# Fusing per-channel-group and per-bank steps of the first phase into single instructions over paired PSUM banks, with the semaphore counts to match

A Trainium2 kernel in raw Bass, reviewed for correctness before it was run.

## The reference

~~~python
import numpy as np
import jax
import jax.numpy as jnp
def _softmax(x, axis=-1):
    return jax.nn.softmax(x, axis=axis)
def _gelu(x):
    return jax.nn.gelu(x, approximate=True)
def _silu(x):
    return jax.nn.silu(x)
def _sigmoid(x):
    return jax.nn.sigmoid(x)
def _layernorm(x, axis=-1, eps=1e-05):
    m = jnp.mean(x, axis=axis, keepdims=True)
    v = jnp.var(x, axis=axis, keepdims=True)
    return (x - m) / jnp.sqrt(v + eps)
def _scatter_add(tgt, idx, src, axis=0):
    return tgt.at[idx].add(src)
def _segment_sum(src, seg, n):
    return jax.ops.segment_sum(src, seg, n)
kernel_name = 'mk_xattn_ffn_d1_seqx_r8_c8794e'
def setup_inputs(seed: int=0):
    np.random.seed(seed)
    _w = jnp.asarray
    def _rec_inputs():
        import jax
        import jax.numpy as jnp
        _rk = jax.random.key(seed)
        x = 0.0001212 + 1 * jax.random.normal(jax.random.fold_in(_rk, 1), (64, 64, 256), jnp.float32)
        _lenS = 64 - jax.random.randint(jax.random.fold_in(_rk, 7), (64,), 0, max(1, 64 // 4) + 1, jnp.int32)
        _lenS2 = 64 - jax.random.randint(jax.random.fold_in(_rk, 8), (64,), 0, max(1, 64 // 4) + 1, jnp.int32)
        _ctx_2048P = jax.random.normal(jax.random.fold_in(_rk, 11), (64, 16, 256), jnp.float32)
        _ctx_2048c = jax.random.dirichlet(jax.random.fold_in(_rk, 511), 0.3 * jnp.ones((16,), jnp.float32), (64, 64))
        _ctx_2048t = jnp.einsum('bsk,bkd->bsd', _ctx_2048c, _ctx_2048P)
        _ctx_2048t = _ctx_2048t * jax.lax.rsqrt(jnp.mean(jnp.square(_ctx_2048t)) + 1e-12) * 0.953939
        ctx_2048 = 0.000173663 + 1.0001 * (_ctx_2048t + 0.3 * jax.random.normal(jax.random.fold_in(_rk, 611), (64, 64, 256), jnp.float32))
        return (x, ctx_2048)
    x, ctx_2048 = _rec_inputs()
    def _L0_xattn_setup():
        import jax, jax.numpy as jnp
        import numpy as np
        B_DIM, T_DIM, C_DIM = (16, 128, 256)
        def _wkv(w, u, k, v):
            Bn, Tn, Cn = k.shape
            NEG_INF = jnp.float32(-1e+38)
            def step(carry, kv_t):
                p, q, o = carry
                kt, vt = kv_t
                no = jnp.maximum(o, u + kt)
                A = jnp.exp(o - no)
                E = jnp.exp(u + kt - no)
                y = (A * p + E * vt) / (A * q + E)
                no2 = jnp.maximum(w + o, kt)
                A2 = jnp.exp(w + o - no2)
                E2 = jnp.exp(kt - no2)
                return ((A2 * p + E2 * vt, A2 * q + E2, no2), y)
            init = (jnp.zeros((Bn, Cn), k.dtype), jnp.zeros((Bn, Cn), k.dtype), jnp.full((Bn, Cn), NEG_INF, k.dtype))
            kT = jnp.moveaxis(k, 1, 0)
            vT = jnp.moveaxis(v, 1, 0)
            _, yT = jax.lax.scan(step, init, (kT, vT))
            return jnp.moveaxis(yT, 0, 1)
        key = jax.random.key(seed)
        k1, k2, k3, k4 = jax.random.split(key, 4)
        w = -jnp.exp(jax.random.normal(k1, (C_DIM,), jnp.float32))
        u = jax.random.normal(k2, (C_DIM,), jnp.float32)
        k = jax.random.normal(k3, (B_DIM, T_DIM, C_DIM), jnp.float32)
        v = jax.random.normal(k4, (B_DIM, T_DIM, C_DIM), jnp.float32)
        return {'B': B_DIM, 'T': T_DIM, 'C': C_DIM, 'w': w, 'u': u, 'k': k, 'v': v}
    _L0_xattn_all = _L0_xattn_setup()
    _L0_xattn_in = {k: v for k, v in _L0_xattn_all.items() if k in ('w', 'u')}
    del _L0_xattn_all
    def _L0_ffn_setup():
        import jax, jax.numpy as jnp
        import numpy as np
        B, S, H, I, E = (2, 256, 256, 176, 8)
        TOP_K = 2
        key = jax.random.key(seed)
        k0, k1, k2, k3, k4 = jax.random.split(key, 5)
        scale = float(np.sqrt(2.0 / (H + I)))
        return {'hidden_states': jax.random.normal(k0, (B, S, H), dtype=jnp.float32), 'router_w': jax.random.normal(k1, (E, H), dtype=jnp.float32) * H ** (-0.5), 'gate_w': jax.random.normal(k2, (E, I, H), dtype=jnp.float32) * scale, 'up_w': jax.random.normal(k3, (E, I, H), dtype=jnp.float32) * scale, 'down_w': jax.random.normal(k4, (E, H, I), dtype=jnp.float32) * scale}
    _L0_ffn_all = _L0_ffn_setup()
    _L0_ffn_in = {k: v for k, v in _L0_ffn_all.items() if k in ('router_w', 'gate_w', 'up_w', 'down_w')}
    del _L0_ffn_all
    return {'x': x, 'ctx_2048': ctx_2048, 'L0_xattn_w': _L0_xattn_in['w'], 'L0_xattn_u': _L0_xattn_in['u'], 'L0_ffn_router_w': _L0_ffn_in['router_w'], 'L0_ffn_gate_w': _L0_ffn_in['gate_w'], 'L0_ffn_up_w': _L0_ffn_in['up_w'], 'L0_ffn_down_w': _L0_ffn_in['down_w']}
def reference(x, ctx_2048, L0_xattn_w, L0_xattn_u, L0_ffn_router_w, L0_ffn_gate_w, L0_ffn_up_w, L0_ffn_down_w):
    import jax
    import jax.numpy as jnp
    def _L0_xattn_ref(B, T, C, w, u, k, v):
        import jax, jax.numpy as jnp
        import numpy as np
        B_DIM, T_DIM, C_DIM = (16, 128, 256)
        def _wkv(w, u, k, v):
            Bn, Tn, Cn = k.shape
            NEG_INF = jnp.float32(-1e+38)
            def step(carry, kv_t):
                p, q, o = carry
                kt, vt = kv_t
                no = jnp.maximum(o, u + kt)
                A = jnp.exp(o - no)
                E = jnp.exp(u + kt - no)
                y = (A * p + E * vt) / (A * q + E)
                no2 = jnp.maximum(w + o, kt)
                A2 = jnp.exp(w + o - no2)
                E2 = jnp.exp(kt - no2)
                return ((A2 * p + E2 * vt, A2 * q + E2, no2), y)
            init = (jnp.zeros((Bn, Cn), k.dtype), jnp.zeros((Bn, Cn), k.dtype), jnp.full((Bn, Cn), NEG_INF, k.dtype))
            kT = jnp.moveaxis(k, 1, 0)
            vT = jnp.moveaxis(v, 1, 0)
            _, yT = jax.lax.scan(step, init, (kT, vT))
            return jnp.moveaxis(yT, 0, 1)
        return _wkv(w, u, k, v)
    def _L0_ffn_ref(hidden_states, router_w, gate_w, up_w, down_w):
        import jax, jax.numpy as jnp
        import numpy as np
        B, S, H, I, E = (2, 256, 256, 176, 8)
        TOP_K = 2
        b, s, h = hidden_states.shape
        e = router_w.shape[0]
        x = hidden_states.reshape(-1, h)
        logits = jnp.einsum('th,eh->te', x, router_w)
        top_vals, top_idx = jax.lax.top_k(logits, TOP_K)
        top_w = jax.nn.softmax(top_vals, axis=-1)
        expert = top_idx[:, 0]
        weight = top_w[:, 0]
        gate = jnp.einsum('th,eih->eti', x, gate_w)
        up = jnp.einsum('th,eih->eti', x, up_w)
        act = jax.nn.silu(gate) * up
        out_e = jnp.einsum('eti,ehi->eth', act, down_w)
        combine = jax.nn.one_hot(expert, e, dtype=x.dtype) * weight[:, None]
        out = jnp.einsum('eth,te->th', out_e, combine)
        return out.reshape(b, s, h)
    x = x + _L0_xattn_ref(64, 64, 256, L0_xattn_w, L0_xattn_u, _layernorm(x, axis=-1), ctx_2048)
    x = x + _L0_ffn_ref(_layernorm(x, axis=-1), L0_ffn_router_w, L0_ffn_gate_w, L0_ffn_up_w, L0_ffn_down_w)
    return x
_drawn_inputs = setup_inputs
def setup_inputs(seed=0):
    import zlib
    import numpy as np
    out = dict(_drawn_inputs(seed))
    spreads = {}
    factors = {}
    for name, (base, spread) in spreads.items():
        noise = np.random.default_rng([zlib.crc32(name.encode()), seed]).standard_normal(out[name].shape)
        drawn = base * np.exp(spread * noise) if base else spread * noise
        out[name] = jnp.asarray(drawn.astype(out[name].dtype))
    for name, factor in factors.items():
        out[name] = (out[name] * factor).astype(out[name].dtype)
    return out
~~~

## The kernel before

This version passed the check below.

Parts that the change does not touch are left out, as marked.

~~~python
from contextlib import ExitStack
import numpy as np
import concourse.bass as bass
from concourse import mybir
P = 128
B, T, C = 64, 64, 256
TOK = B * T
G = C // P
NB = 512
BLOCKS = TOK // NB
JT = NB // P
SEQ = NB // T
NT = TOK // P
E, I = 8, 176
IH = I // 2
BITS = 3
TILES = (TOK + E * (P - 1)) // P
ROUNDS = (TILES + 3) // 4
ROW = C + 4
MEAN, RSTD, GAP = C, C + 1, C + 2
PAD_ID = 2 * TOK
EPS = 1e-5
U_MAX = 56.0
F32, BF16, I32, U32 = mybir.dt.float32, mybir.dt.bfloat16, mybir.dt.int32, mybir.dt.uint32
ALU = mybir.AluOpType
ACT = mybir.ActivationFunctionType
AX = mybir.AxisListType
K_ID, K_LT, K_IOTA, K_E8, K_TILE, K_P, K_EPS, K_ONE, K_POW = 0, 128, 256, 384, 392, 424, 425, 426, 427
K_ALL = 431
def constants():
# ... lines 31 to 40 left out
    k[:, K_POW:K_POW + 4] = 8.0 ** np.arange(4)
    return k
def build(nc, x, x_t, ctx_t, w, u, router, gate_up_t, down_t, consts, out):
    ctx = ExitStack()
    with ctx:
        def sb(name, shape, dt=F32):
            return ctx.enter_context(nc.sbuf_tensor(name, shape, dt))
        def sem(name):
            return ctx.enter_context(nc.semaphore(name))
        def sems(name, n):
            return [sem(f"{name}{k}") for k in range(n)]
        def wait(eng, s, value):
            if not (isinstance(value, int) and value <= 0):
                eng.wait_ge(s, value)
        scratch = nc.dram_tensor("x2_rows", (TOK, ROW), F32, kind="Internal").ap()
        kc = sb("kc", [P, K_ALL])
        ident = kc[:, K_ID:K_ID + P]
        wgu = sb("wgu", [P, G, E, 2 * I])
        wdn = sb("wdn", [IH, 2, E, C])
        wu = sb("wu", [P, 2, G])
        bonus = sb("bonus", [P, G])
        down_by = sb("down_by", [P, G])
        exp_w = sb("exp_w", [P, G])
        exp_u = sb("exp_u", [P, G])
        shrink = sb("shrink", [P, G])
        diag = sb("diag", [P, G, P])
        rw = sb("rw", [E, C])
        rsum = sb("rsum", [E, 1])
        rmean = sb("rmean", [E, 1])
        rwc = sb("rwc", [E, C])
        rwt = sb("rwt", [P, G, E])
        def two(name, shape, dt=F32):
            return [sb(f"{name}{h}", shape, dt) for h in range(2)]
        pool_w = JT * C
        assert TILES * ROW <= 10 * pool_w and G * NB == pool_w
        shared = sb("shared", [P, 10 * pool_w])
        xg = shared[:, 0:TILES * ROW].rearrange("p (n c) -> p n c", c=ROW)
        def pair(n, inner):
            return [shared[:, k * pool_w:(k + 1) * pool_w].rearrange("p (a b) -> p a b", b=inner)
                    for k in (2 * n, 2 * n + 1)]
        xr = pair(0, C)
        xn = pair(1, C)
        xt = pair(2, NB)
        vt = pair(3, NB)
        ek = pair(4, NB)
        eb = two("eb", [P, G, NB])
        ev = two("ev", [P, G, NB])
        sk = two("sk", [P, G, NB])
        sv = two("sv", [P, G, NB])
        decay = two("decay", [P, NB])
        yt = two("yt", [P, G, NB])
        x2t = two("x2t", [P, G, NB])
        row = two("row", [P, JT, ROW])
        six1 = two("six1", [P, JT, 6])
        mv1 = two("mv1", [P, JT, 2])
        lnv1 = two("lnv1", [P, JT])
        rstd1 = two("rstd1", [P, JT])
        nmr1 = two("nmr1", [P, JT])
        six2 = two("six2", [P, JT, 6])
        lnv2 = two("lnv2", [P, JT])
        top = two("top", [P, JT, 8])
        gap = two("gap", [P, JT])
        logit = sb("logit", [P, NT, E])
        best = sb("best", [P, NT])
# ... lines 105 to 140 left out
        def four(name, shape, dt=F32):
            return [sb(f"{name}{k}", shape, dt) for k in range(4)]
        ng = four("ng", [P, C])
        ngt = four("ngt", [P, G, P])
        sg = four("sg", [P, I])
        hh = four("hh", [P, I])
        hht = four("hht", [IH, 2, P])
        th = four("th", [P, 1])
        wt = four("wt", [P, 1])
        ob = four("ob", [P, C])
        bank = [ctx.enter_context(nc.psum_tensor(f"bank{n}", [P, 512], F32)) for n in range(8)]
        kt_ps, num_ps = bank[0:2], bank[4:6]
        rows_ps = [bank[n][:, :].rearrange("p (j c) -> p j c", j=2) for n in (2, 6)]
        logit_ps = bank[7][:, 0:JT * E].rearrange("p (j e) -> p j e", e=E)
        rwt_ps = bank[7][:, 0:G * E].rearrange("p (g e) -> p g e", e=E)
        rank_ps = bank[0][:, 0:E * NT].rearrange("p (e i) -> p e i", e=E)
        tot_ps = bank[1][:, 0:E * NT].rearrange("p (e i) -> p e i", e=E)
        id_ps = bank[2][:, 0:2 * TILES]
        ngt_ps, gu_ps, hht_ps, o_ps = bank[0:2], bank[2:4], bank[4:6], bank[6:8]
        const_in, wu_in, rw_in, wgu_in, wdn_in = (sem(n) for n in (
            "const_in", "wu_in", "rw_in", "wgu_in", "wdn_in"))
        fills_ready, decay_ready = (sem(n) for n in ("fills_ready", "decay_ready"))
        setup_v, exp_wu_ready, diag_ready, rwt_tr, rwt_ready = (sem(n) for n in (
            "setup_v", "exp_wu_ready", "diag_ready", "rwt_tr", "rwt_ready"))
        x_in, xt_in, v_in, rows_out = (sems(n, 2) for n in ("x_in", "xt_in", "v_in", "rows_out"))
        six1_ready, mv1_ready, lnv1_ready, rstd1_ready, nmr1_ready, xn_ready = (sems(n, 2) for n in (
            "six1_ready", "mv1_ready", "lnv1_ready", "rstd1_ready", "nmr1_ready", "xn_ready"))
        kt_ready, ek_ready, eb_ready, ev_ready, sv_ready, sk_ready = (sems(n, 2) for n in (
            "kt_ready", "ek_ready", "eb_ready", "ev_ready", "sv_ready", "sk_ready"))
        den_ready, num_ready, lnd_ready, rd_ready, y0_ready, y_ready, x2t_ready = (sems(n, 2) for n in (
            "den_ready", "num_ready", "lnd_ready", "rd_ready", "y0_ready", "y_ready", "x2t_ready"))
        rows_ready, rows_read, logit_ready, logit_read = (sems(n, 2) for n in (
            "rows_ready", "rows_read", "logit_ready", "logit_read"))
        six2_ready, mv2_ready, lnv2_ready, rstd2_ready, gap_ready, row_ready = (sems(n, 2) for n in (
            "six2_ready", "mv2_ready", "lnv2_ready", "rstd2_ready", "gap_ready", "row_ready"))
# ... lines 176 to 186 left out
        def back(t, n, slots):
            i, k = t
            k -= n
            while k < 0:
                k += slots
                i = i - 1
            return i, k
        def rows_of(t):
            i, k = t
            return xg[:, bass.ds(4 * i + k, 1), :].rearrange("p o c -> p (o c)")
        def ahead2(t):
            i, h = t
            return (i, 1) if h == 0 else (i + 1, 0)
        def ahead(t, n):
            i, k = t
            return (i, k + n) if k + n < 4 else (i + 1, k + n - 4)
        def run(eng, step, first, loop, last, slots):
            if loop is None:
                for s in range(first, last):
                    step((s // slots, s % slots), s)
                return
            for s in range(first, loop[0] * slots):
                step((s // slots, s % slots), s)
# ... lines 210 to 214 left out
        LO_DVE, LO_ACT = ((0, 10), (10, 20)), ((20, 26), (26, 32))
        def lo_args(a, b):
            part = [P, b - a, P]
            return (at_lo[:, a:b, :], iota_b[:, :].unsqueeze(1).to_broadcast(part),
                    lo_b[:, a:b].unsqueeze(2).to_broadcast(part))
        LAG = 4
        STEPS = BLOCKS + LAG
        LOOP1 = None
        LOOP3 = (1, TILES // 4)
        def active(s, lag):
            return s is None or 0 <= s - lag < BLOCKS
        def live(s, ahead):
            return s is None or 0 <= s + ahead < TILES
        x_v = x.rearrange("(b j p) c -> p b j c", j=JT, p=P)
        xt_v = x_t.rearrange("(g p) (b n) -> p b g n", p=P, n=NB)
        ct_v = ctx_t.rearrange("(g p) (b n) -> p b g n", p=P, n=NB)
        sc_v = scratch.rearrange("(b j p) c -> p b j c", j=JT, p=P)
        def by_seq(a):
            return a.rearrange("p (s t) -> p s t", t=T)
        blk = ctx.enter_context(nc.Block())
        @blk.sync
        def _(sp):
            def load_rows(t):
                i, h = t
                wait(sp, xn_ready[h], i)
                sp.dma_start(xr[h][:, :, :], x_v[:, 2 * i + h]).then_inc(x_in[h], 16)
            def load_ctx(t):
                i, h = t
                wait(sp, ev_ready[h], 2 * i)
                wait(sp, y0_ready[h], i)
                sp.dma_start(vt[h][:, :, :], ct_v[:, 2 * i + h]).then_inc(v_in[h], 16)
# ... lines 246 to 252 left out
            def store(t):
                i, h = t
                wait(sp, row_ready[h], i + 1)
                sp.dma_start(sc_v[:, 2 * i + h], row[h][:, :, :]).then_inc(rows_out[h], 16)
            def step(t, s):
                if active(s, -1):
# ... lines 259 to 268 left out
            run(sp, step, 0, LOOP1, STEPS, 2)
            for k in range(4):
                wait(sp, put_out[k], 16 * len(range(k, TILES, 4)))
        @blk.gpsimd
        def _(pool):
            def weigh(t):
                i, h = t
                wait(pool, v_in[h], 16 * (i + 1))
                wait(pool, num_ready[h], 2 * i)
                for g in range(G):
                    wait(pool, ek_ready[h], 2 * i + g + 1)
                    nc.gpsimd.tensor_tensor(ev[h][:, g, :], ek[h][:, g, :], vt[h][:, g, :],
                                            ALU.mult).then_inc(ev_ready[h], 1)
            def residual(t):
                i, h = t
                wait(pool, xt_in[h], 16 * (i + 1))
                wait(pool, y0_ready[h], i + 1)
                wait(pool, rows_ready[h], 2 * i)
                wait(pool, logit_ready[h], i)
                for g in range(G if 2 * i + h < BLOCKS - 1 else 1):
                    wait(pool, y_ready[h], 2 * i + g + 1)
                    nc.gpsimd.tensor_tensor(x2t[h][:, g, :], yt[h][:, g, :], xt[h][:, g, :],
                                            ALU.add).then_inc(x2t_ready[h], 1)
            def denominator(t):
                i, h = t
                for g in range(G):
                    wait(pool, eb_ready[h], 2 * i + g + 1)
                    wait(pool, sk_ready[h], 2 * i + g + 1)
                    now = by_seq(eb[h][:, g, :])[:, :, 1:T]
                    nc.gpsimd.tensor_tensor(now, now, by_seq(sk[h][:, g, :])[:, :, 0:T - 1], ALU.add)\
                        .then_inc(den_ready[h], 1)
            def step(t, s):
                if active(s, 2):
                    denominator(back(t, 2, 2))
                if active(s, 1):
                    weigh(back(t, 1, 2))
                if active(s, 2):
                    residual(back(t, 2, 2))
            nc.gpsimd.memset(same_e[:, :, 1:NT], 1.0)
            nc.gpsimd.memset(same_e[:, :, 0:1], 0.0)
            for g in range(G):
                nc.gpsimd.memset(decay[g][:, :], 0.0)
            nc.gpsimd.memset(one_b[:, :], 1.0)
            nc.gpsimd.memset(ones8[:, :], 1.0)
            nc.gpsimd.memset(expert_f[:, :], 0.0)
            nc.gpsimd.memset(row[0][:, :, GAP:ROW], 0.0)
            nc.gpsimd.memset(row[1][:, :, GAP:ROW], 0.0).then_inc(fills_ready, 1)
            run(pool, step, 0, LOOP1, STEPS, 2)
            pool.wait_ge(lo_ready, 1)
            for a, b in LO_ACT:
                nc.gpsimd.tensor_tensor(*lo_args(a, b), ALU.subtract).then_inc(off_lo_ready, 1)
            for h in range(2):
                wait(pool, rows_out[h], 16 * (BLOCKS // 2))
            pool.wait_ge(table_ready, 1)
            def gather(n):
                wait(pool, ng_ready[n % 4], n // 4)
                pool.indirect_dma_start(
                    out=xg[:, n, :], out_offset=None, in_=scratch,
                    in_offset=bass.IndirectOffsetOnAxis(ap=get_id[:, n:n + 1], axis=0)).then_inc(xg_in[n % 4], 16)
            def scatter(n):
                wait(pool, ob_ready[n % 4], n // 4 + 1)
                pool.indirect_dma_start(
                    out=out, out_offset=bass.IndirectOffsetOnAxis(ap=put_id[:, n:n + 1], axis=0),
                    in_=ob[n % 4][:, :], in_offset=None, bounds_check=TOK - 1, oob_is_err=False)\
                    .then_inc(put_out[n % 4], 16)
            LEAD = 7
# ... lines 335 to 341 left out
        def _(act):
            act.dma_start(kc[:, :], consts).then_inc(const_in, 16)
            act.dma_start(wu[:, 0, :], w).then_inc(wu_in, 16)
            act.dma_start(wu[:, 1, :], u).then_inc(wu_in, 16)
            act.dma_start(rw[:, :], router).then_inc(rw_in, 16)
            nc.scalar.preload_act_table_set("natural_log_exp_and_others")
            def evacuate(t):
                i, h = t
                wait(act, rows_out[h], 16 * i)
                for q in range(2):
                    wait(act, rows_ready[h], 2 * i + q + 1)
                    nc.scalar.activation(row[h][:, 2 * q:2 * q + 2, 0:C], rows_ps[q], ACT.Copy).then_inc(rows_read[h], 1)
            def ln2(t):
                i, h = t
                wait(act, mv2_ready[h], i + 1)
                nc.scalar.activation(lnv2[h][:, :], row[h][:, :, RSTD], ACT.Ln, bias=kc[:, K_EPS:K_EPS + 1])\
                    .then_inc(lnv2_ready[h], 1)
                wait(act, lnv2_ready[h], i + 1)
                nc.scalar.activation(row[h][:, :, RSTD], lnv2[h][:, :], ACT.Exp, scale=-0.5).then_inc(rstd2_ready[h], 1)
            def exp_k(t):
                i, h = t
                wait(act, ev_ready[h], 2 * i)
                wait(act, sk_ready[h], 2 * i)
                for g in range(G):
                    wait(act, kt_ready[h], 2 * i + g + 1)
                    nc.scalar.activation(ek[h][:, g, :], kt_ps[g][:, :], ACT.Exp).then_inc(ek_ready[h], 1)
            def exp_ku(t):
                i, h = t
                wait(act, y_ready[h], 2 * i)
                for g in range(G):
                    nc.scalar.activation(eb[h][:, g, :], kt_ps[g][:, :], ACT.Exp, bias=bonus[:, g:g + 1])\
                        .then_inc(eb_ready[h], 1)
            def invert(t, g):
                i, h = t
                wait(act, den_ready[h], 2 * i + g + 1)
                now = by_seq(eb[h][:, g, :])[:, :, 1:T]
                nc.scalar.activation(now, now, ACT.Ln, scale=shrink[:, g:g + 1]).then_inc(lnd_ready[h], 1)
                wait(act, lnd_ready[h], 2 * i + g + 1)
                nc.scalar.activation(now, now, ACT.Exp, bias=down_by[:, g:g + 1], scale=-1.0).then_inc(rd_ready[h], 1)
            def start_y(t):
                i, h = t
                wait(act, v_in[h], 16 * (i + 1))
                wait(act, x2t_ready[h], 2 * i)
                nc.scalar.activation(yt[h][:, :, 0:NB:T], vt[h][:, :, 0:NB:T], ACT.Copy).then_inc(y0_ready[h], 1)
            def exp_wu():
                act.wait_ge(wu_in, 32)
                act.wait_ge(setup_v, 2)
                nc.scalar.activation(exp_w[:, :], wu[:, 0, :], ACT.Exp)
                nc.scalar.activation(shrink[:, :], down_by[:, :], ACT.Exp)
                nc.scalar.activation(exp_u[:, :], bonus[:, :], ACT.Exp).then_inc(exp_wu_ready, 1)
            def ln1(t):
                i, h = t
                wait(act, mv1_ready[h], i + 1)
                nc.scalar.activation(lnv1[h][:, :], mv1[h][:, :, 1], ACT.Ln, bias=kc[:, K_EPS:K_EPS + 1])\
                    .then_inc(lnv1_ready[h], 1)
                wait(act, lnv1_ready[h], i + 1)
                nc.scalar.activation(rstd1[h][:, :], lnv1[h][:, :], ACT.Exp, scale=-0.5).then_inc(rstd1_ready[h], 1)
            def normalise(t):
                i, h = t
                wait(act, x_in[h], 16 * (i + 1))
                wait(act, nmr1_ready[h], i + 1)
                wait(act, kt_ready[h], 2 * i)
                for j in range(JT):
                    last = nc.scalar.activation(xn[h][:, j, :], xr[h][:, j, :], ACT.Identity,
                                                bias=nmr1[h][:, j:j + 1], scale=rstd1[h][:, j:j + 1])
                last.then_inc(xn_ready[h], 1)
            def step(t, s):
                if active(s, 1):
                    exp_k(back(t, 1, 2))
                if active(s, 2):
                    invert(back(t, 2, 2), 0)
# ... lines 413 to 434 left out
            act.wait_ge(at_hi_ready, 1)
            nc.scalar.activation(num_hi[:, :, 1, :], at_hi[:, :, :], ACT.Copy, scale=kc[:, K_P:K_P + 1])\
                .then_inc(num_hi_ready, 1)
            for c, (a, b) in enumerate(LO_ACT):
                act.wait_ge(off_lo_ready, c + 1)
                nc.scalar.activation(at_lo[:, a:b, :], at_lo[:, a:b, :], ACT.Square).then_inc(off_sq_ready, 1)
                act.wait_ge(off_sq_ready, c + 1)
                nc.scalar.activation(at_lo[:, a:b, :], at_lo[:, a:b, :], ACT.Relu, bias=kc[:, K_ONE:K_ONE + 1], scale=-1.0)\
                    .then_inc(at_lo_act, 1)
            def evacuate3(t):
# ... lines 445 to 447 left out
                nc.scalar.activation(ngt[k][:, :, :], ngt_ps[k % 2][:, 0:G * P].rearrange("p (g n) -> p g n", g=G),
                                     ACT.Copy).then_inc(ngt_ready[k], 1)
            def silu(t):
                i, k = t
# ... lines 452 to 464 left out
            run(act, step3, 0, LOOP3, TILES, 4)
        @blk.tensor
        def _(pe):
            pe.wait_ge(const_in, 16)
            def router_to_channels():
                pe.wait_ge(rwt_tr, 1)
                for g in range(G):
                    last = nc.tensor.transpose(rwt_ps[:, g, :], rwc[:, g * P:(g + 1) * P], kc[0:E, K_ID:K_ID + E])
                last.then_inc(rwt_tr, 1)
            def rows(t):
                i, h = t
                pi, ph = back(t, 1, 2)
                wait(pe, x2t_ready[h], 2 * i + 2)
                wait(pe, logit_read[ph], pi + 1)
                for j in range(JT):
                    for g in range(G):
                        last = nc.tensor.matmul(logit_ps[:, j, :], x2t[h][:, g, j * P:(j + 1) * P], rwt[:, g, :],
                                                start=(g == 0), stop=(g == G - 1))
                last.then_inc(logit_ready[h], 1)
                for q in range(2):
                    wait(pe, rows_read[ph], 2 * pi + q + 1)
                    for j in range(2):
                        cols = slice((2 * q + j) * P, (2 * q + j + 1) * P)
                        for g in range(G):
                            last = nc.tensor.transpose(rows_ps[q][:, j, g * P:(g + 1) * P], x2t[h][:, g, cols], ident)
                    last.then_inc(rows_ready[h], 1)
            def read_out(t):
                i, h = t
                pi, ph = back(t, 1, 2)
                for g in range(G):
                    wait(pe, sv_ready[h], 2 * i + g + 1)
                    wait(pe, y_ready[ph], 2 * pi + g + 1)
                    nc.tensor.matmul(num_ps[g][:, :], diag[:, g, :], ev[h][:, g, :], start=True, stop=False)
                    nc.tensor.matmul(by_seq(num_ps[g][:, :])[:, :, 1:T], ident,
                                     by_seq(sv[h][:, g, :])[:, :, 0:T - 1],
                                     start=False, stop=True).then_inc(num_ready[h], 1)
            def to_channels(t):
                i, h = t
                pi, ph = back(t, 1, 2)
                wait(pe, xn_ready[h], i + 1)
                for g in range(G):
                    wait(pe, eb_ready[ph], 2 * pi + g + 1)
                    for j in range(JT):
                        last = nc.tensor.transpose(kt_ps[g][:, j * P:(j + 1) * P], xn[h][:, j, g * P:(g + 1) * P], ident)
                    last.then_inc(kt_ready[h], 1)
            def step(t, s):
                if active(s, 2):
                    read_out(back(t, 2, 2))
                if active(s, 3):
                    rows(back(t, 3, 2))
                if active(s, 0):
                    to_channels(t)
            run(pe, step, 0, LOOP1, 2, 2)
            router_to_channels()
# ... lines 519 to 522 left out
            pe.wait_ge(hot_ready, 2)
            nc.tensor.matmul(bank[0][:, 0:E * NT], lt_b[:, :], hot[:, :, :].rearrange("p e i -> p (e i)"), start=True, stop=True)
            nc.tensor.matmul(bank[1][:, 0:E * NT], one_b[:, :], hot[:, :, :].rearrange("p e i -> p (e i)"),
                             start=True, stop=True).then_inc(rank_ready, 1)
            pe.wait_ge(num_hi_ready, 2)
            chunks = [(LO_DVE[0], at_lo_dve, 1), (LO_ACT[0], at_lo_act, 1), (LO_DVE[1], at_lo_dve, 2),
                      (LO_ACT[1], at_lo_act, 2)]
            for c, ((a, b), ready, count) in enumerate(chunks):
                pe.wait_ge(ready, count)
                for n in range(a, b):
                    last = nc.tensor.matmul(id_ps, at_lo[:, n, :], num_hi[:, n, :, :].rearrange("p a t -> p (a t)"),
                                            start=(c == 0 and n == a), stop=(c == 3 and n == b - 1))
            last.then_inc(id_ready, 1)
# ... lines 536 to 540 left out
            def transpose_x(t):
# ... lines 542 to 545 left out
                for g in range(G):
                    last = nc.tensor.transpose(ngt_ps[k % 2][:, g * P:(g + 1) * P], ng[k][:, g * P:(g + 1) * P], ident)
                last.then_inc(ngt_tr[k], 1)
            def round_experts(i):
                packed = nc.values_load(word[0:1, bass.ds(i, 1)], engines=[mybir.EngineType.PE], min_val=0,
                                        max_val=(1 << 5 * BITS) - 1,
                                        skip_runtime_bounds_check_because="five sums of E - 1 comparisons")
                return [(packed >> BITS * k) & (E - 1) for k in range(5)]
            def offsets(t, s):
                k = t[1]
# ... lines 556 to 558 left out
            def gate_up(t, at):
# ... lines 560 to 563 left out
                for g in range(G):
                    last = nc.tensor.matmul(gu_ps[k % 2][:, 0:2 * I], ngt[k][:, g, :],
                                            wgu_flat[:, g, bass.ds(at, 2 * I)],
                                            start=(g == 0), stop=(g == G - 1))
                last.then_inc(gu_ready[k], 1)
            def transpose_h(t):
# ... lines 570 to 573 left out
                for a in range(2):
                    last = nc.tensor.transpose(hht_ps[k % 2][0:IH, a * P:(a + 1) * P], hh[k][:, a * IH:(a + 1) * IH], ident)
                last.then_inc(hht_tr[k], 1)
            def down(t, at):
# ... lines 578 to 581 left out
                for a in range(2):
                    last = nc.tensor.matmul(o_ps[k % 2][:, 0:C], hht[k][:, a, :],
                                            wdn_flat[:, a, bass.ds(at, C)],
                                            start=(a == 0), stop=(a == 1))
# ... lines 586 to 603 left out
        def _(dve):
            vec = nc.vector
            def setup_bonus():
                dve.wait_ge(wu_in, 32)
                vec.tensor_scalar_min(bonus[:, :], wu[:, 1, :], U_MAX).then_inc(setup_v, 1)
                dve.wait_ge(setup_v, 1)
                vec.tensor_scalar(down_by[:, :], bonus[:, :], -1.0, 0.0, ALU.mult, ALU.min).then_inc(setup_v, 1)
            def setup_decay():
                dve.wait_ge(fills_ready, 1)
                dve.wait_ge(exp_wu_ready, 1)
                for g in range(G):
                    last = vec.tensor_copy(by_seq(decay[g][:, :])[:, :, 1:T],
                                           exp_w[:, g:g + 1].unsqueeze(2).to_broadcast([P, SEQ, T - 1]))
                last.then_inc(decay_ready, 1)
            def setup_router():
                dve.wait_ge(rw_in, 16)
                vec.reduce_sum(rsum[:, :], rw[:, :], AX.X).then_inc(setup_v, 1)
                for g in range(G):
                    last = vec.tensor_scalar_mul(diag[:, g, :], ident, exp_u[:, g:g + 1])
                last.then_inc(diag_ready, 1)
                dve.wait_ge(setup_v, 3)
# ... lines 625 to 630 left out
            def keep_router():
                dve.wait_ge(rwt_tr, 2)
                vec.tensor_copy(rwt[:, :, :], rwt_ps).then_inc(rwt_ready, 1)
            def stats1(t):
                i, h = t
                wait(dve, x_in[h], 16 * (i + 1))
                wait(dve, xn_ready[h], i)
                for j in range(JT):
                    last = vec.bn_stats(six1[h][:, j, :], xr[h][:, j, :])
                last.then_inc(six1_ready[h], 1)
                wait_apart(dve, six1_ready[h], i + 1)
                for j in range(JT):
                    last = vec.bn_aggr(mv1[h][:, j, :], six1[h][:, j, :])
                last.then_inc(mv1_ready[h], 1)
            def shift1(t):
                i, h = t
                wait(dve, rstd1_ready[h], i + 1)
                vec.scalar_tensor_tensor(out=nmr1[h][:, :], in0=mv1[h][:, :, 0], scalar=-1.0, in1=rstd1[h][:, :],
                                         op0=ALU.mult, op1=ALU.mult).then_inc(nmr1_ready[h], 1)
            def scans(t):
                i, h = t
                wait(dve, num_ready[h], 2 * i)
                wait(dve, den_ready[h], 2 * i)
                for state, data, ready, done in ((sk, ek, ek_ready, sk_ready), (sv, ev, ev_ready, sv_ready)):
                    for g in range(G):
                        wait(dve, ready[h], 2 * i + g + 1)
                        vec.tensor_tensor_scan(state[h][:, g, :], decay[g][:, :], data[h][:, g, :], 0.0,
                                               ALU.mult, ALU.add).then_inc(done[h], 1)
            def divide(t):
                i, h = t
                wait(dve, x2t_ready[h], 2 * i)
                for g in range(G):
                    wait(dve, num_ready[h], 2 * i + g + 1)
                    wait(dve, rd_ready[h], 2 * i + g + 1)
                    vec.tensor_tensor(by_seq(yt[h][:, g, :])[:, :, 1:T], by_seq(num_ps[g][:, :])[:, :, 1:T],
                                      by_seq(eb[h][:, g, :])[:, :, 1:T], ALU.mult).then_inc(y_ready[h], 1)
            def add_last(t):
                i, h = t
                wait(dve, xt_in[h], 16 * (i + 1))
                wait(dve, y0_ready[h], i + 1)
                wait(dve, rows_ready[h], 2 * i)
                wait(dve, logit_ready[h], i)
                wait(dve, y_ready[h], 2 * i + G)
                vec.tensor_tensor(x2t[h][:, 1, :], yt[h][:, 1, :], xt[h][:, 1, :], ALU.add).then_inc(x2t_ready[h], 1)
            def keep_logits(t):
                i, h = t
                wait(dve, rows_out[h], 16 * i)
                wait(dve, logit_ready[h], i + 1)
                vec.tensor_copy(logit[:, bass.ds((2 * i + h) * JT, JT), :], logit_ps)
                for j in range(JT):
                    last = vec.max(top[h][:, j, :], logit_ps[:, j, :])
                last.then_inc(logit_read[h], 1)
            def stats2(t):
                i, h = t
                for j in range(JT):
                    if j % 2 == 0:
                        wait(dve, rows_read[h], 2 * i + j // 2 + 1)
                    last = vec.bn_stats(six2[h][:, j, :], row[h][:, j, 0:C])
                last.then_inc(six2_ready[h], 1)
                wait(dve, logit_read[h], i + 1)
                vec.tensor_sub(gap[h][:, :], top[h][:, :, 0], top[h][:, :, 1]).then_inc(gap_ready[h], 1)
                wait_apart(dve, six2_ready[h], i + 1)
                for j in range(JT):
                    last = vec.bn_aggr(row[h][:, j, MEAN:RSTD + 1], six2[h][:, j, :])
                last.then_inc(mv2_ready[h], 1)
            def scale_gap(t):
                i, h = t
                wait(dve, rstd2_ready[h], i + 1)
                wait(dve, gap_ready[h], i + 1)
                vec.tensor_tensor(row[h][:, :, GAP], gap[h][:, :], row[h][:, :, RSTD], ALU.mult)\
                    .then_inc(row_ready[h], 1)
            def step(t, s):
# ... lines 703 to 726 left out
            add_last(final)
            done = [0]
            def link(ins):
                done[0] += 1
                ins.then_inc(route_v, 1)
                dve.wait_ge(route_v, done[0])
            def first_best(a, b):
                wide = [P, b - a, E]
                e8 = kc[:, K_E8:K_E8 + E].unsqueeze(1).to_broadcast(wide)
                link(vec.tensor_reduce(best[:, a:b], logit[:, a:b, :], AX.X, ALU.max))
                link(vec.tensor_tensor(is_best[:, a:b, :], logit[:, a:b, :], best[:, a:b].unsqueeze(2).to_broadcast(wide),
                                       ALU.is_ge))
                link(vec.tensor_tensor(cand[:, a:b, :], is_best[:, a:b, :], e8, ALU.mult))
                link(vec.tensor_reduce(first[:, a:b], cand[:, a:b, :], AX.X, ALU.min))
                vec.tensor_tensor(hot[:, :, a:b].rearrange("p e i -> p i e"), e8,
# ... lines 742 to 745 left out
            dve.wait_ge(logit_read[1], BLOCKS // 2 - 1)
            first_best(0, NT - JT)
            keep_logits(final)
            dve.wait_ge(logit_read[1], BLOCKS // 2)
            first_best(NT - JT, NT)
            stats2(late)
            stats2(final)
            dve.wait_ge(rank_ready, 1)
            dve.wait_ge(hot_ready, 2)
            link(vec.tensor_tensor_scan(upto[:, :, :].rearrange("p e i -> p (e i)"), same_e[:, :, :].rearrange("p e i -> p (e i)"),
                                        bank[1][:, 0:E * NT], 0.0, ALU.mult, ALU.add))
            link(vec.tensor_scalar_add(cnt_i[:, :], upto[:, :, NT - 1], float(P - 1)))
            link(vec.tensor_single_scalar(nt_i[:, :], cnt_i[:, :], 7, ALU.arith_shift_right))
            link(vec.tensor_copy(nt_f[:, :], nt_i[:, :]))
            link(vec.tensor_tensor_scan(end_f[:, :], ones8[:, :], nt_f[:, :], 0.0, ALU.mult, ALU.add))
            vec.tensor_tensor(before[:, :, :], upto[:, :, :], tot_ps, ALU.subtract)
            link(vec.tensor_sub(base[:, :], end_f[:, :], nt_f[:, :]))
            scale_gap(late)
            scale_gap(final)
            link(vec.tensor_tensor(slot3[:, :, :], before[:, :, :], rank_ps, ALU.add))
            link(vec.scalar_tensor_tensor(out=before[:, :, :], in0=base[:, :].unsqueeze(2).to_broadcast([P, E, NT]),
                                          scalar=float(P), in1=slot3[:, :, :], op0=ALU.mult, op1=ALU.add))
# ... lines 768 to 778 left out
            vec.tensor_tensor(num_hi[:, :, 0, :], at_hi[:, :, :],
                              tile_b[:, :].unsqueeze(2).to_broadcast(per_tile), ALU.mult).then_inc(num_hi_ready, 1)
            dve.wait_ge(lo_ready, 1)
            for a, b in LO_DVE:
# ... lines 783 to 795 left out
            vec.scalar_tensor_tensor(out=word[:, :], in0=expert_f[:, 4:4 * ROUNDS + 4:4], scalar=float(1 << 4 * BITS),
                                     in1=word_f[:, :], op0=ALU.mult, op1=ALU.add).then_inc(word_ready, 1)
            def normalise3(t):
                i, k = t
# ... lines 800 to 802 left out
                vec.tensor_scalar(ng[k][:, :], xt_[:, 0:C], xt_[:, MEAN:MEAN + 1], xt_[:, RSTD:RSTD + 1],
                                  ALU.subtract, ALU.mult).then_inc(ng_ready[k], 1)
            def hidden(t):
                i, k = t
                wait(dve, sg_ready[k], i + 1)
                wait(dve, hht_tr[k], i)
                vec.tensor_tensor(hh[k][:, :], gu_ps[k % 2][:, I:2 * I], sg[k][:, :], ALU.mult).then_inc(hh_ready[k], 1)
                wait(dve, th_ready[k], i + 1)
                vec.tensor_scalar(wt[k][:, :], th[k][:, :], 0.5, 0.5, ALU.mult, ALU.add).then_inc(wt_ready[k], 1)
            def evacuate_h(t):
                i, k = t
# ... lines 814 to 817 left out
            def finish(t):
# ... lines 819 to 822 left out
                vec.scalar_tensor_tensor(out=ob[k][:, :], in0=o_ps[k % 2][:, 0:C], scalar=wt[k][:, 0:1],
                                         in1=rows_of(t)[:, 0:C], op0=ALU.mult, op1=ALU.add).then_inc(ob_ready[k], 1)
            def step3(t, s):
                if live(s, 3):
# ... lines 827 to 835 left out
def kernel(x, ctx_2048, L0_xattn_w, L0_xattn_u, L0_ffn_router_w, L0_ffn_gate_w, L0_ffn_up_w, L0_ffn_down_w):
# ... lines 837 to 854 left out
    args = [nc.dram_tensor(n, a.shape, mybir.dt.from_np(a.dtype), kind="ExternalInput").ap() for n, a in arrays.items()]
    out = nc.dram_tensor("out", (TOK, C), F32, kind="ExternalOutput").ap()
# ... lines 857 to 860 left out
~~~

## The change

The first phase issued several instructions once per channel group or PSUM bank. The change allocates PSUM as four two-bank tensors, so that ScalarE can take one `Exp` over both key banks and one `Copy` over both row banks. It also stores `decay` as one `[P, G, NB]` tensor, so that one VectorE scan covers both groups, with the zero at each sequence start resetting the state across the group boundary. Semaphores whose producer now runs once per block step by one instead of two, and the waits are restated accordingly, which saves fixed per-instruction cost.

~~~diff
--- before.py
+++ after.py
@@ -86,9 +86,9 @@
         eb = two("eb", [P, G, NB])
         ev = two("ev", [P, G, NB])
         sk = two("sk", [P, G, NB])
         sv = two("sv", [P, G, NB])
-        decay = two("decay", [P, NB])
+        decay = sb("decay", [P, G, NB])
         yt = two("yt", [P, G, NB])
         x2t = two("x2t", [P, G, NB])
         row = two("row", [P, JT, ROW])
         six1 = two("six1", [P, JT, 6])
@@ -147,13 +147,14 @@
         hht = four("hht", [IH, 2, P])
         th = four("th", [P, 1])
         wt = four("wt", [P, 1])
         ob = four("ob", [P, C])
-        bank = [ctx.enter_context(nc.psum_tensor(f"bank{n}", [P, 512], F32)) for n in range(8)]
-        kt_ps, num_ps = bank[0:2], bank[4:6]
-        rows_ps = [bank[n][:, :].rearrange("p (j c) -> p j c", j=2) for n in (2, 6)]
-        logit_ps = bank[7][:, 0:JT * E].rearrange("p (j e) -> p j e", e=E)
-        rwt_ps = bank[7][:, 0:G * E].rearrange("p (g e) -> p g e", e=E)
+        banks = [ctx.enter_context(nc.psum_tensor(f"banks{n}", [P, 2, 512], F32)) for n in range(4)]
+        bank = [banks[n // 2][:, n % 2, :] for n in range(8)]
+        kt_ps, num_ps = banks[0], banks[2]
+        rows_ps = banks[1][:, :, :].rearrange("p q (j c) -> p q j c", j=2)
+        logit_ps = bank[6][:, 0:JT * E].rearrange("p (j e) -> p j e", e=E)
+        rwt_ps = bank[6][:, 0:G * E].rearrange("p (g e) -> p g e", e=E)
         rank_ps = bank[0][:, 0:E * NT].rearrange("p (e i) -> p e i", e=E)
         tot_ps = bank[1][:, 0:E * NT].rearrange("p (e i) -> p e i", e=E)
         id_ps = bank[2][:, 0:2 * TILES]
         ngt_ps, gu_ps, hht_ps, o_ps = bank[0:2], bank[2:4], bank[4:6], bank[6:8]
@@ -228,8 +229,10 @@
         x_v = x.rearrange("(b j p) c -> p b j c", j=JT, p=P)
         xt_v = x_t.rearrange("(g p) (b n) -> p b g n", p=P, n=NB)
         ct_v = ctx_t.rearrange("(g p) (b n) -> p b g n", p=P, n=NB)
         sc_v = scratch.rearrange("(b j p) c -> p b j c", j=JT, p=P)
+        def flat(a):
+            return a[:, :, :].rearrange("p g n -> p (g n)")
         def by_seq(a):
             return a.rearrange("p (s t) -> p s t", t=T)
         blk = ctx.enter_context(nc.Block())
         @blk.sync
@@ -274,17 +277,17 @@
             def weigh(t):
                 i, h = t
                 wait(pool, v_in[h], 16 * (i + 1))
                 wait(pool, num_ready[h], 2 * i)
-                for g in range(G):
-                    wait(pool, ek_ready[h], 2 * i + g + 1)
+                wait(pool, ek_ready[h], i + 1)
+                for g in range(G):
                     nc.gpsimd.tensor_tensor(ev[h][:, g, :], ek[h][:, g, :], vt[h][:, g, :],
                                             ALU.mult).then_inc(ev_ready[h], 1)
             def residual(t):
                 i, h = t
                 wait(pool, xt_in[h], 16 * (i + 1))
                 wait(pool, y0_ready[h], i + 1)
-                wait(pool, rows_ready[h], 2 * i)
+                wait(pool, rows_ready[h], i)
                 wait(pool, logit_ready[h], i)
                 for g in range(G if 2 * i + h < BLOCKS - 1 else 1):
                     wait(pool, y_ready[h], 2 * i + g + 1)
                     nc.gpsimd.tensor_tensor(x2t[h][:, g, :], yt[h][:, g, :], xt[h][:, g, :],
@@ -292,9 +295,9 @@
             def denominator(t):
                 i, h = t
                 for g in range(G):
                     wait(pool, eb_ready[h], 2 * i + g + 1)
-                    wait(pool, sk_ready[h], 2 * i + g + 1)
+                    wait(pool, sk_ready[h], i + 1)
                     now = by_seq(eb[h][:, g, :])[:, :, 1:T]
                     nc.gpsimd.tensor_tensor(now, now, by_seq(sk[h][:, g, :])[:, :, 0:T - 1], ALU.add)\
                         .then_inc(den_ready[h], 1)
             def step(t, s):
@@ -306,9 +309,9 @@
                     residual(back(t, 2, 2))
             nc.gpsimd.memset(same_e[:, :, 1:NT], 1.0)
             nc.gpsimd.memset(same_e[:, :, 0:1], 0.0)
             for g in range(G):
-                nc.gpsimd.memset(decay[g][:, :], 0.0)
+                nc.gpsimd.memset(decay[:, g, :], 0.0)
             nc.gpsimd.memset(one_b[:, :], 1.0)
             nc.gpsimd.memset(ones8[:, :], 1.0)
             nc.gpsimd.memset(expert_f[:, :], 0.0)
             nc.gpsimd.memset(row[0][:, :, GAP:ROW], 0.0)
@@ -347,11 +350,11 @@
             nc.scalar.preload_act_table_set("natural_log_exp_and_others")
             def evacuate(t):
                 i, h = t
                 wait(act, rows_out[h], 16 * i)
-                for q in range(2):
-                    wait(act, rows_ready[h], 2 * i + q + 1)
-                    nc.scalar.activation(row[h][:, 2 * q:2 * q + 2, 0:C], rows_ps[q], ACT.Copy).then_inc(rows_read[h], 1)
+                wait(act, rows_ready[h], i + 1)
+                nc.scalar.activation(row[h][:, :, 0:C].rearrange("p (q j) c -> p q j c", q=2), rows_ps,
+                                     ACT.Copy).then_inc(rows_read[h], 1)
             def ln2(t):
                 i, h = t
                 wait(act, mv2_ready[h], i + 1)
                 nc.scalar.activation(lnv2[h][:, :], row[h][:, :, RSTD], ACT.Ln, bias=kc[:, K_EPS:K_EPS + 1])\
@@ -361,16 +364,15 @@
             def exp_k(t):
                 i, h = t
                 wait(act, ev_ready[h], 2 * i)
                 wait(act, sk_ready[h], 2 * i)
-                for g in range(G):
-                    wait(act, kt_ready[h], 2 * i + g + 1)
-                    nc.scalar.activation(ek[h][:, g, :], kt_ps[g][:, :], ACT.Exp).then_inc(ek_ready[h], 1)
+                wait(act, kt_ready[h], i + 1)
+                nc.scalar.activation(ek[h][:, :, :], kt_ps[:, :, :], ACT.Exp).then_inc(ek_ready[h], 1)
             def exp_ku(t):
                 i, h = t
                 wait(act, y_ready[h], 2 * i)
                 for g in range(G):
-                    nc.scalar.activation(eb[h][:, g, :], kt_ps[g][:, :], ACT.Exp, bias=bonus[:, g:g + 1])\
+                    nc.scalar.activation(eb[h][:, g, :], kt_ps[:, g, :], ACT.Exp, bias=bonus[:, g:g + 1])\
                         .then_inc(eb_ready[h], 1)
             def invert(t, g):
                 i, h = t
                 wait(act, den_ready[h], 2 * i + g + 1)
@@ -399,9 +401,9 @@
             def normalise(t):
                 i, h = t
                 wait(act, x_in[h], 16 * (i + 1))
                 wait(act, nmr1_ready[h], i + 1)
-                wait(act, kt_ready[h], 2 * i)
+                wait(act, kt_ready[h], i)
                 for j in range(JT):
                     last = nc.scalar.activation(xn[h][:, j, :], xr[h][:, j, :], ACT.Identity,
                                                 bias=nmr1[h][:, j:j + 1], scale=rstd1[h][:, j:j + 1])
                 last.then_inc(xn_ready[h], 1)
@@ -480,23 +482,22 @@
                     for g in range(G):
                         last = nc.tensor.matmul(logit_ps[:, j, :], x2t[h][:, g, j * P:(j + 1) * P], rwt[:, g, :],
                                                 start=(g == 0), stop=(g == G - 1))
                 last.then_inc(logit_ready[h], 1)
-                for q in range(2):
-                    wait(pe, rows_read[ph], 2 * pi + q + 1)
-                    for j in range(2):
-                        cols = slice((2 * q + j) * P, (2 * q + j + 1) * P)
-                        for g in range(G):
-                            last = nc.tensor.transpose(rows_ps[q][:, j, g * P:(g + 1) * P], x2t[h][:, g, cols], ident)
-                    last.then_inc(rows_ready[h], 1)
+                wait(pe, rows_read[ph], pi + 1)
+                for j in range(JT):
+                    for g in range(G):
+                        last = nc.tensor.transpose(rows_ps[:, j // 2, j % 2, g * P:(g + 1) * P],
+                                                   x2t[h][:, g, j * P:(j + 1) * P], ident)
+                last.then_inc(rows_ready[h], 1)
             def read_out(t):
                 i, h = t
                 pi, ph = back(t, 1, 2)
                 for g in range(G):
-                    wait(pe, sv_ready[h], 2 * i + g + 1)
+                    wait(pe, sv_ready[h], i + 1)
                     wait(pe, y_ready[ph], 2 * pi + g + 1)
-                    nc.tensor.matmul(num_ps[g][:, :], diag[:, g, :], ev[h][:, g, :], start=True, stop=False)
-                    nc.tensor.matmul(by_seq(num_ps[g][:, :])[:, :, 1:T], ident,
+                    nc.tensor.matmul(num_ps[:, g, :], diag[:, g, :], ev[h][:, g, :], start=True, stop=False)
+                    nc.tensor.matmul(by_seq(num_ps[:, g, :])[:, :, 1:T], ident,
                                      by_seq(sv[h][:, g, :])[:, :, 0:T - 1],
                                      start=False, stop=True).then_inc(num_ready[h], 1)
             def to_channels(t):
                 i, h = t
@@ -504,10 +505,10 @@
                 wait(pe, xn_ready[h], i + 1)
                 for g in range(G):
                     wait(pe, eb_ready[ph], 2 * pi + g + 1)
                     for j in range(JT):
-                        last = nc.tensor.transpose(kt_ps[g][:, j * P:(j + 1) * P], xn[h][:, j, g * P:(g + 1) * P], ident)
-                    last.then_inc(kt_ready[h], 1)
+                        last = nc.tensor.transpose(kt_ps[:, g, j * P:(j + 1) * P], xn[h][:, j, g * P:(g + 1) * P], ident)
+                last.then_inc(kt_ready[h], 1)
             def step(t, s):
                 if active(s, 2):
                     read_out(back(t, 2, 2))
                 if active(s, 3):
@@ -611,9 +612,9 @@
             def setup_decay():
                 dve.wait_ge(fills_ready, 1)
                 dve.wait_ge(exp_wu_ready, 1)
                 for g in range(G):
-                    last = vec.tensor_copy(by_seq(decay[g][:, :])[:, :, 1:T],
+                    last = vec.tensor_copy(by_seq(decay[:, g, :])[:, :, 1:T],
                                            exp_w[:, g:g + 1].unsqueeze(2).to_broadcast([P, SEQ, T - 1]))
                 last.then_inc(decay_ready, 1)
             def setup_router():
                 dve.wait_ge(rw_in, 16)
@@ -650,26 +651,26 @@
             def scans(t):
                 i, h = t
                 wait(dve, num_ready[h], 2 * i)
                 wait(dve, den_ready[h], 2 * i)
-                for state, data, ready, done in ((sk, ek, ek_ready, sk_ready), (sv, ev, ev_ready, sv_ready)):
-                    for g in range(G):
-                        wait(dve, ready[h], 2 * i + g + 1)
-                        vec.tensor_tensor_scan(state[h][:, g, :], decay[g][:, :], data[h][:, g, :], 0.0,
-                                               ALU.mult, ALU.add).then_inc(done[h], 1)
+                for state, data, ready, count, done in ((sk, ek, ek_ready, i + 1, sk_ready),
+                                                        (sv, ev, ev_ready, 2 * i + G, sv_ready)):
+                    wait(dve, ready[h], count)
+                    vec.tensor_tensor_scan(flat(state[h]), flat(decay), flat(data[h]), 0.0, ALU.mult, ALU.add)\
+                        .then_inc(done[h], 1)
             def divide(t):
                 i, h = t
                 wait(dve, x2t_ready[h], 2 * i)
                 for g in range(G):
                     wait(dve, num_ready[h], 2 * i + g + 1)
                     wait(dve, rd_ready[h], 2 * i + g + 1)
-                    vec.tensor_tensor(by_seq(yt[h][:, g, :])[:, :, 1:T], by_seq(num_ps[g][:, :])[:, :, 1:T],
+                    vec.tensor_tensor(by_seq(yt[h][:, g, :])[:, :, 1:T], by_seq(num_ps[:, g, :])[:, :, 1:T],
                                       by_seq(eb[h][:, g, :])[:, :, 1:T], ALU.mult).then_inc(y_ready[h], 1)
             def add_last(t):
                 i, h = t
                 wait(dve, xt_in[h], 16 * (i + 1))
                 wait(dve, y0_ready[h], i + 1)
-                wait(dve, rows_ready[h], 2 * i)
+                wait(dve, rows_ready[h], i)
                 wait(dve, logit_ready[h], i)
                 wait(dve, y_ready[h], 2 * i + G)
                 vec.tensor_tensor(x2t[h][:, 1, :], yt[h][:, 1, :], xt[h][:, 1, :], ALU.add).then_inc(x2t_ready[h], 1)
             def keep_logits(t):
@@ -681,11 +682,10 @@
                     last = vec.max(top[h][:, j, :], logit_ps[:, j, :])
                 last.then_inc(logit_read[h], 1)
             def stats2(t):
                 i, h = t
+                wait(dve, rows_read[h], i + 1)
                 for j in range(JT):
-                    if j % 2 == 0:
-                        wait(dve, rows_read[h], 2 * i + j // 2 + 1)
                     last = vec.bn_stats(six2[h][:, j, :], row[h][:, j, 0:C])
                 last.then_inc(six2_ready[h], 1)
                 wait(dve, logit_read[h], i + 1)
                 vec.tensor_sub(gap[h][:, :], top[h][:, :, 0], top[h][:, :, 1]).then_inc(gap_ready[h], 1)
~~~

## The check

The check is the build for the chip, then a run in the instruction-level simulator with its race detector on. The run must end, and the outputs must be finite and agree with the reference within bounds. The ways it can end:

A. it passes
B. a data race: two accesses to the same memory (SBUF, PSUM or DRAM) that nothing orders, a PSUM bank conflict among them
C. a semaphore race: a wait that different increments can meet, or an increment or clear that is not ordered with a wait and can change what the wait sees
D. deadlock or hang: instructions wait on each other for ever, whether the build finds the cycle, the simulator stops, or the run times out
E. NaN or inf turns up in an output or on the way
F. wrong values: finite, but they differ from the reference by more than the check allows
G. a read of memory that was never written or still holds another tile's data, or an access out of bounds
H. the build refuses the kernel: no space, an operand or instruction that the hardware rules do not allow, or a check of the builder such as low-precision accumulation
I. the chip stops the program with an error

## The review, before the run

`BLOCKS` is 4096 / 512 = 8 and `LOOP1 = None`, so phase one is unrolled. Each half `h` sees trips i = 0..3. Six semaphore families drop from two increments per trip to one: `kt_ready`, `ek_ready`, `sk_ready`, `sv_ready`, `rows_ready` and `rows_read`. The main risk is a wait that still uses the old scale.

**Semaphore counts**
- `kt_ready`: one increment at the end of `to_channels`. `exp_k` waits `i + 1` and `normalise` waits `i`. Consistent.
- `ek_ready`: one from `exp_k`. `weigh` and `scans` wait `i + 1`. Consistent.
- `sv_ready`: one from `scans`. `read_out` waits `i + 1`. Consistent.
- `rows_ready`: one from `rows`. `evacuate` waits `i + 1`; `residual` and `add_last` wait `i`. Consistent.
- `rows_read`: one from `evacuate`. `rows` waits `pi + 1` and `stats2` waits `i + 1`. Consistent.
- `ev_ready`, `eb_ready`, `den_ready`, `num_ready`, `y_ready` and `x2t_ready` still step by two. Their waits, including the new `2 * i + G` in `scans`, fit.
- `sk_ready`: one increment per trip from the fused scan. `denominator` was changed to `i + 1`. `exp_k` still has `wait(act, sk_ready[h], 2 * i)`. **This line deserves the least trust.**

**Working that line out**
- At i = 0 the value is 0 and `wait` skips it, so blocks 0 and 1 pass.
- Block 2 is (i, h) = (1, 0), reached by ScalarE at s = 3 through `exp_k(back(t, 1, 2))`. It needs `sk_ready[0] >= 2`.
- Only `scans` of block 0 has incremented that semaphore, so it stands at 1.
- The second increment comes from `scans` of block 2. That call first executes `wait(dve, ready[h], count)` with `ek_ready[0] >= 2`.
- The second `ek_ready[0]` increment is the `Exp` standing behind ScalarE's blocked wait. ScalarE therefore waits for VectorE and VectorE waits for ScalarE.
- No other shown code increments `sk_ready`.
- The neighbouring waits can be met: `ev_ready[0] >= 2` from `weigh` of block 0, and `kt_ready[0] >= 2` once PE finishes `to_channels` of block 2. The latter needs `eb_ready[1]`, which ScalarE supplied at s = 2.
- The remaining engines then starve. `invert` for block 1 follows `exp_k` in ScalarE's s = 3 step, so it never runs.

**Buffers and banks**
- `ek` reuse is guarded by `ev_ready` and `sk_ready`. The intended bound is `i`; the line as written over-waits, so it cannot produce a race.
- `sk` and `sv` rewrites wait on `den_ready` and `num_ready` at `2 * i`. Safe.
- Key banks 0 and 1: the two-bank `Exp` waits for all transposes. PE rewrites each bank only after that group's `eb_ready`, which follows the `Exp` in ScalarE order.
- Rows move to banks 2 and 3, and logits and router to bank 6. Numerators stay in 4 and 5, so no two live uses share a bank.
- Row transposes wait for the whole previous evacuation.

**Shapes and build**
- Four `[P, 2, 512]` F32 tensors fill exactly 16 KiB per partition.
- Every matmul or transpose output stays within one 2 KiB bank. Only ScalarE reads span two, which the Trainium skill's "Advanced Engine Details and Errata" page allows on trn2.
- The `evacuate` output splits `[P, 4, 256]` into `[P, 2, 2, 256]` with row step 260, a plain four-dimensional pattern.
- `flat` merges contiguous dimensions of `ek`, `ev`, `sk`, `sv` and `decay`.

**Numerics**
- `setup_decay` writes only `1:T`, so the memset leaves zero at each sequence start. At flat index 512 the multiplier is 0 and group 1 starts fresh, so the fused scan equals the two separate scans.
- No new uninitialised read appears.

The values would be right if the program progressed, but it stops at the third block.

Chances: A 2%, B 2%, C 1%, D 92%, E 0.5%, F 0.5%, G 0.5%, H 1%, I 0.5%.

Forecast: D

## The result

The version deadlocked.

~~~text
DeadlockException: Deadlock detected!
simulate(): machine quiescent with 8 timeline(s) still parked — deadlock:
  core 0 I-1113: parked on SemWait { wait: SyncWait { sync_type: semaphore, id: 131, ant_name: Some("xn_ready1"), wait_mode: sem_ge_imm, wait_value: Some(2), wait_reg: None }, receive_overhead_ns: 12 }
  core 0 I-176: parked on SemWait { wait: SyncWait { sync_type: semaphore, id: 134, ant_name: Some("ek_ready0"), wait_mode: sem_ge_imm, wait_value: Some(2), wait_reg: None }, receive_overhead_ns: 35 }
  core 0 I-177: parked on DeviceAcquire { device: Engine { engine: Pool, component: WAIT_STAGE }, role: OTHER, parts: DeviceParts { mask: 65535, mode: 0 } }
  core 0 I-180: parked on DeviceAcquire { device: Engine { engine: Pool, component: WAIT_STAGE }, role: OTHER, parts: DeviceParts { mask: 65535, mode: 0 } }
  core 0 I-1989: parked on SemWait { wait: SyncWait { sync_type: semaphore, id: 127, ant_name: Some("rstd1_ready1"), wait_mode: sem_ge_imm, wait_value: Some(2), wait_reg: None }, receive_overhead_ns: 7 }
  core 0 I-1991: parked on DeviceAcquire { device: Engine { engine: DVE, component: WAIT_STAGE }, role: OTHER, parts: DeviceParts { mask: 65535, mode: 0 } }
  core 0 I-669: parked on SemWait { wait: SyncWait { sync_type: semaphore, id: 142, ant_name: Some("sk_ready0"), wait_mode: sem_ge_imm, wait_value: Some(2), wait_reg: None }, receive_overhead_ns: 4 }
  core 0 I-73: parked on SemWait { wait: SyncWait { sync_type: semaphore, id: 153, ant_name: Some("y0_ready1"), wait_mode: sem_ge_imm, wait_value: Some(1), wait_reg: None }, receive_overhead_ns: 0 }
  Core 0: ACT waits for DVE, DVE waits for ACT.
  The program has branches, so an instruction said to be still to come may never run.
  Core 0: ACT is stuck at I-669 (EventSemaphore, just before kernel.py:369): sk_ready0 (Sem142) is 1 and must be >= 2. DVE I-1999 (TensorScalarPtr, kernel.py:658) would add 1, but comes 6 instructions after I-1989, where DVE is stuck; 2 more instructions would add to it.
  Core 0: DVE is stuck at I-1989 (TensorScalarPtr, kernel.py:649): rstd1_ready1 (Sem127) is 1 and must be >= 2. ACT I-678 (Activation, kernel.py:400) would add 1, but comes 5 instructions after I-669, where ACT is stuck; 2 more instructions would add to it.
  Core 0: PL is stuck at I-176 (TensorTensor, kernel.py:283): ek_ready0 (Sem134) is 1 and must be >= 2. ACT I-670 (Activation, kernel.py:369) would add 1, but comes 1 instruction after I-669, where ACT is stuck; 2 more instructions would add to it.
[cut]
~~~

## The repair

A later version passed the same check. Against the failing version:

~~~diff
--- before.py
+++ after.py
@@ -358,19 +358,19 @@
                 i, h = t
                 wait(act, mv2_ready[h], i + 1)
                 nc.scalar.activation(lnv2[h][:, :], row[h][:, :, RSTD], ACT.Ln, bias=kc[:, K_EPS:K_EPS + 1])\
                     .then_inc(lnv2_ready[h], 1)
                 wait(act, lnv2_ready[h], i + 1)
                 nc.scalar.activation(row[h][:, :, RSTD], lnv2[h][:, :], ACT.Exp, scale=-0.5).then_inc(rstd2_ready[h], 1)
             def exp_k(t):
                 i, h = t
                 wait(act, ev_ready[h], 2 * i)
-                wait(act, sk_ready[h], 2 * i)
+                wait(act, sk_ready[h], i)
                 wait(act, kt_ready[h], i + 1)
                 nc.scalar.activation(ek[h][:, :, :], kt_ps[:, :, :], ACT.Exp).then_inc(ek_ready[h], 1)
             def exp_ku(t):
                 i, h = t
                 wait(act, y_ready[h], 2 * i)
                 for g in range(G):
                     nc.scalar.activation(eb[h][:, g, :], kt_ps[:, g, :], ACT.Exp, bias=bonus[:, g:g + 1])\
                         .then_inc(eb_ready[h], 1)
             def invert(t, g):
~~~

## Why

**The fault.** The change fused the two per-group scans into one instruction, so `scans` now increments `sk_ready[h]` once per trip instead of twice. One consumer was restated: `denominator` waits `i + 1`. The other kept the old scale. In `exp_k`, ScalarE still runs `wait(act, sk_ready[h], 2 * i)`, although the lines below it were rewritten.

**The arithmetic.** `BLOCKS` is 8, so each half `h` sees trips i = 0..3.
- At i = 0 the wait value is 0 and `wait` skips it.
- Half 0 at i = 1 is block 2, and the wait asks for 2. Before that point only block 0's scan has incremented `sk_ready[0]`, so it stands at 1.
- The second increment is block 2's own scan, which reads the `ek` that this same `exp_k` has yet to write.

The wait asks for a result of the instruction behind it, so no ordering of VectorE's work could satisfy it.

**The message, in code order.**
- ScalarE: the wait at I-669 comes first, then the `Exp` I-670 (kernel.py:369), then I-678 (kernel.py:400), five instructions after I-669. The tool reads `sk_ready0 (Sem142) is 1 and must be >= 2`.
- VectorE: I-1989 (kernel.py:649) comes first, then I-1999 (kernel.py:658), six instructions later. I-1989 is `shift1`, the only instruction shown that waits on `rstd1_ready`. Value 2 on half 1 means i = 1, so it is block 3. I-1999 would be the second of four increments on `sk_ready0`, since the tool counts two more after it, so it is block 2's scan.
- ScalarE therefore waits for I-1999, which lies behind I-1989. I-1989 waits for I-678, which lies behind I-669.

That is the cycle the tool prints: `ACT waits for DVE, DVE waits for ACT.` Had VectorE reached I-1999, it would have met a second cycle at once: the scan waits for `ek_ready[0] >= 2`, and I-670 supplies that.

**The other parked engines.** GpSimd at I-176 is `weigh` for block 2, waiting for I-670. The waits on `xn_ready1 >= 2` and `y0_ready1 >= 1` need `normalise` of block 3 and `start_y` of block 1. Both run on ScalarE. These engines are starved and are not the cause.

**The repair.** One line changes: `wait(act, sk_ready[h], i)`. Block 2 now needs 1, which block 0's scan has already supplied; blocks 4 and 6 need 2 and 3, which blocks 2 and 4 supply. Half 1 counts the same way.

This is a cure. The wait exists so that `ek[h]` is not overwritten while an earlier scan still reads it. With one scan increment per trip, `i` means that every earlier scan of `ek[h]` has finished. The other reader of `ek`, `weigh`, is still covered by `wait(act, ev_ready[h], 2 * i)`, which is right because `weigh` still increments twice per trip.

The repair changes nothing else. The paired PSUM banks, the fused scan, the two-bank activations and the other restated waits passed the check as they stood.

**Not settled.** The tool output is cut, so any further lines of it are unknown. The call order inside VectorE's step is left out, so why `shift1` of block 3 precedes the scan of block 2 is seen only from the tool's instruction order.

## On a chip

Yes, the program would hang on a chip too, since the value 2 can only come from an instruction that depends on the blocked one. This rests on the code and on the Trainium skill's "Debugging Trainium Hangs" page, which lists an unsatisfiable set of semaphore waits as a cause of kernel hangs. A chip run is not run.

## The review in hindsight

The review was right in letter, line and trip. The deciding step was listing each semaphore whose step fell from two to one and checking every waiter: "`exp_k` still has `wait(act, sk_ready[h], 2 * i)`". It then put numbers on block 2: the semaphore "stands at 1" against a demand of 2.

One detail differs from the run. The review closed the cycle at block 2's `scans`, where VectorE would wait for `ek_ready[0] >= 2`. The tool found VectorE parked earlier, at `shift1` of block 3, on `rstd1_ready1`, six instructions before that scan. VectorE's step order is in lines left out, so this could not be read beforehand. The cycle the review gave is also real and would have held VectorE had it got that far, so the forecast did not depend on the detail.

## What to carry to other kernels

When several instructions that each add 1 to a semaphore are fused into one that adds 1, the semaphore's count per trip falls, so list every wait on it on every engine and restate each one. Include the waits that guard reuse of a buffer, which often sit in another engine's code. A reuse wait left at the old scale, like the one here, holds nothing back on the first trip, where its value is 0, so put numbers into the second trip and ask whether the increment it needs lies behind the wait itself.
